# A change to a kernel

A Trainium2 kernel in Tile for eight cores. Each change is traced through the code before it is run; then its result is given, and at the end why.

## The inputs

From the reference program:

~~~python
kernel_name = 'mk_adj_preln_d1_adj_r2_a94aad'
_drawn_inputs = setup_float32
def setup_float32(seed: int=0):
    np.random.seed(seed)
    _w = jnp.asarray
    def _rec_inputs():
        import jax
        import jax.numpy as jnp
        _gk = jax.random.key(0)
        x = 7.22e-05 + 1 * jax.random.normal(jax.random.fold_in(_gk, 1), (8, 1024, 512), jnp.float32)
        _a = jax.random.bernoulli(jax.random.fold_in(_gk, 2), 0.015625, (8, 1024, 1024))
        _a = jnp.logical_or(_a, jnp.swapaxes(_a, -1, -2))
        _a = jnp.logical_or(_a, jnp.eye(1024, dtype=bool))
        _af = _a.astype(jnp.float32)
        _af = _af * jax.random.uniform(jax.random.fold_in(_gk, 3), (8, 1024, 1024), jnp.float32, 0.05, 4.42607)
        adj = _af
        return (x, adj)
    x, adj = _rec_inputs()
    def _L0_gnn_setup():
        import jax, jax.numpy as jnp
        import numpy as np
        NUM_HEADS = 16
        key = jax.random.key(0)
        ks = jax.random.split(key, 7)
        B, N, D = (16, 256, 512)
        return {'x': jax.random.normal(ks[0], (B, N, D), dtype=jnp.float32), 'spatial_encoding': jax.random.normal(ks[1], (B, N, N), dtype=jnp.float32), 'edge_encoding': jax.random.normal(ks[2], (B, N, N), dtype=jnp.float32), 'Wq': jax.random.normal(ks[3], (D, D), dtype=jnp.float32) * D ** (-0.5), 'Wk': jax.random.normal(ks[4], (D, D), dtype=jnp.float32) * D ** (-0.5), 'Wv': jax.random.normal(ks[5], (D, D), dtype=jnp.float32) * D ** (-0.5), 'Wo': jax.random.normal(ks[6], (D, D), dtype=jnp.float32) * D ** (-0.5)}
    _L0_gnn_all = _L0_gnn_setup()
    _L0_gnn_in = {k: v for k, v in _L0_gnn_all.items() if k in ('Wq', 'Wk', 'Wv', 'Wo')}
    del _L0_gnn_all
    return {'x': x, 'adj': adj, 'L0_gnn_Wq': _L0_gnn_in['Wq'], 'L0_gnn_Wk': _L0_gnn_in['Wk'], 'L0_gnn_Wv': _L0_gnn_in['Wv'], 'L0_gnn_Wo': _L0_gnn_in['Wo']}
def setup_float32(seed=0):
    import zlib
    import numpy as np
    out = dict(_drawn_inputs(seed))
    spreads = {}
    factors = {'L0_gnn_Wq': 3.331, 'L0_gnn_Wk': 3.282}
    for name, (base, spread) in spreads.items():
        noise = np.random.default_rng([zlib.crc32(name.encode()), seed]).standard_normal(out[name].shape)
        drawn = base * np.exp(spread * noise) if base else spread * noise
        out[name] = jnp.asarray(drawn.astype(out[name].dtype))
    for name, factor in factors.items():
        out[name] = (out[name] * factor).astype(out[name].dtype)
    return out
def setup_inputs():
    return {k: jnp.asarray(v).astype(jnp.bfloat16) for k, v in setup_float32(0).items()}
~~~

## The kernel

This version passes the check below.

~~~python
from concourse import mybir
import concourse.bass as bass
import concourse.masks as masks
BF = mybir.dt.bfloat16
F32 = mybir.dt.float32
ACTF = mybir.ActivationFunctionType
ALU = mybir.AluOpType
ET_ = mybir.EngineType
N, D, H, HD = 1024, 512, 16, 32
NT = N // 128
KT = D // 128
HG = 4
CH = 256
NCH = N // CH
SCALE = D ** -0.5
EPS = 1e-5
LAG = 5
def input_shard_spec():
    ax = ("core_a", "core_b", "hbm")
    return {"x": (ax, None, None), "adj": (ax, None, None)}
def kernel(tc, ins, outs):
    nc = tc.nc
    x, adj = ins["x"], ins["adj"]
    out = outs[0]
    with (
        tc.sbuf_pool(name="const", bufs=1) as cp,
        tc.sbuf_pool(name="work", bufs=2) as wp,
        tc.sbuf_pool(name="pp", bufs=8) as pp,
        tc.sbuf_pool(name="gat", bufs=2) as gp,
        tc.psum_pool(name="ps_s", bufs=2) as ps_s,
        tc.psum_pool(name="ps_a", bufs=1) as ps_a,
        tc.psum_pool(name="ps_m", bufs=1) as ps_m,
    ):
        xs = cp.tile([128, NT, D], BF, name="xs")
        xr = x[0].rearrange("(t p) d -> p t d", p=128)
        wraw = {nm: cp.tile([128, KT, D], BF, name="raw" + nm) for nm in ("Wk", "Wq", "Wv", "Wo")}
        wr = {nm: ins["L0_gnn_" + nm][:, :].rearrange("(t p) d -> p t d", p=128) for nm in wraw}
        adjs = cp.tile([128, NT, N], BF, name="adjs")
        ar = adj[0].rearrange("(t p) m -> p t m", p=128)
        for i in range(2):
            nc.sync.dma_start(out=xs[:, 2 * i:2 * i + 2, :], in_=xr[:, 2 * i:2 * i + 2, :])
        for nm in ("Wk", "Wq"):
            nc.sync.dma_start(out=wraw[nm][:, 0, :], in_=wr[nm][:, 0, :])
        nc.sync.dma_start(out=xs[:, 4:8, :], in_=xr[:, 4:8, :])
        nc.sync.dma_start(out=adjs[:, 0:2, :], in_=ar[:, 0:2, :])
        nc.sync.dma_start(out=wraw["Wv"][:], in_=wr["Wv"])
        nc.sync.dma_start(out=adjs[:, 2:4, :], in_=ar[:, 2:4, :])
        for nm in ("Wk", "Wq"):
            nc.sync.dma_start(out=wraw[nm][:, 1:4, :], in_=wr[nm][:, 1:4, :])
        for c in (2, 3):
            nc.sync.dma_start(out=adjs[:, 2 * c:2 * c + 2, :], in_=ar[:, 2 * c:2 * c + 2, :])
        nc.sync.dma_start(out=wraw["Wo"][:], in_=wr["Wo"])
        warm = cp.tile([128, 512], BF, name="warm")
        nc.gpsimd.memset(warm[:], 0.0)
        ident = cp.tile([128, 128], BF, name="ident")
        masks.make_identity(nc, ident[:])
        Vx = [cp.tile([128, H, HD + 1], BF, name=f"V{t}") for t in range(NT)]
        for t in range(NT):
            nc.gpsimd.memset(Vx[t][:, :, HD:HD + 1], 1.0)
        hT = [cp.tile([128, KT, 512], BF, name=f"hT{h}") for h in range(2)]
        hn = [cp.tile([128, D], BF, name=f"hn{t}") for t in range(NT)]
        wkq = [cp.tile([128, 2, KT, 128], BF, name=f"wkq{g}") for g in range(HG)]
        wT = {nm: cp.tile([128, KT, D], BF, name="T" + nm) for nm in ("Wv", "Wo")}
        qT = [cp.tile([128, N], BF, name=f"qT{g}") for g in range(HG)]
        kT = [cp.tile([128, N], BF, name=f"kT{g}") for g in range(HG)]
        ET = [cp.tile([128, NT, CH], BF, name=f"ET{c}") for c in range(NCH)]
        with tc.manual_schedule(engines={ET_.PE, ET_.Activation, ET_.DVE}):
            def dummy(n, pool=None, name="misc"):
                p = (pool or ps_m).tile([128, 512], F32, name=name)
                for i in range(n):
                    nc.tensor.matmul(p[:], warm[:, 0:128], warm[:], start=True, stop=True, skip_group_check=True)
            def ln_stats(hf):
                ts = range(hf * 4, hf * 4 + 4)
                st = wp.tile([128, 4, 6], F32, name="st")
                mv = wp.tile([128, 4, 2], F32, name="mv")
                for j, t in enumerate(ts):
                    nc.vector.bn_stats(st[:, j, :], xs[:, t, :])
                for j, t in enumerate(ts):
                    nc.vector.bn_aggr(mv[:, j, :], st[:, j, :])
                ve = wp.tile([128, 4], F32, name="ve")
                nc.vector.tensor_scalar(ve[:], mv[:, :, 1], EPS, None, op0=ALU.add)
                lv = wp.tile([128, 4], F32, name="lv")
                nc.scalar.activation(lv[:], ve[:], ACTF.Ln)
                rs = wp.tile([128, 4], F32, name="rs")
                nc.scalar.activation(rs[:], lv[:], ACTF.Exp, scale=-0.5)
                return mv, rs
            def ln_norm(hf, mv, rs, on_act):
                nb = wp.tile([128, 4], F32, name="nb")
                nc.vector.scalar_tensor_tensor(nb[:], mv[:, :, 0], -1.0, rs[:], op0=ALU.mult, op1=ALU.mult)
                for j in range(4):
                    t = hf * 4 + j
                    if j in on_act:
                        nc.scalar.activation(hn[t][:], xs[:, t, :], ACTF.Identity, bias=nb[:, j:j + 1],
                                             scale=rs[:, j:j + 1])
                    else:
                        nc.vector.tensor_scalar(hn[t][:], xs[:, t, :], rs[:, j:j + 1], nb[:, j:j + 1],
                                                op0=ALU.mult, op1=ALU.add)
            def trans_h(hf, act):
                p = ps_s.tile([128, KT, 512], BF, name="s")
                for j in range(4):
                    for kt in range(KT):
                        nc.tensor.transpose(p[:, kt, j * 128:(j + 1) * 128],
                                            hn[hf * 4 + j][:, kt * 128:(kt + 1) * 128], ident[:])
                if act:
                    nc.scalar.activation(hT[hf][:, 0:2], p[:, 0:2], ACTF.Relu)
                    nc.vector.tensor_scalar(hT[hf][:, 2:4], p[:, 2:4], 0.0, None, op0=ALU.max)
                else:
                    nc.vector.tensor_scalar(hT[hf][:], p[:], 0.0, None, op0=ALU.max)
            def job_kq(g, copy=nc.vector.tensor_copy, pool=(ps_m, "misc")):
                p = {}
                def step(i):
                    if i == 0:
                        p[0] = pool[0].tile([128, 2, KT, 128], BF, name=pool[1])
                    nm = ("Wk", "Wq")[i]
                    for kt in range(KT):
                        nc.tensor.transpose(p[0][:, i, kt, :], wraw[nm][:, g, kt * 128:(kt + 1) * 128], ident[:])
                    if i == 1:
                        copy(wkq[g][:], p[0][:])
                return [lambda i=i: step(i) for i in range(2)]
            def job_trans(nm, kh, pool=(ps_m, "misc")):
                p = {}
                def step(k2):
                    if k2 == 0:
                        p[0] = pool[0].tile([128, 2, 512], BF, name=pool[1])
                    kt = kh * 2 + k2
                    for ot in range(KT):
                        nc.tensor.transpose(p[0][:, k2, ot * 128:(ot + 1) * 128],
                                            wraw[nm][:, ot, kt * 128:(kt + 1) * 128], ident[:])
                    if k2 == 1:
                        nc.vector.tensor_copy(wT[nm][:, kh * 2:kh * 2 + 2, :], p[0][:])
                return [lambda i=i: step(i) for i in range(2)]
            def job_proj(which, g, hf):
                p = {}
                dst = (kT, qT)[which]
                def step(kt):
                    if kt == 0:
                        p[0] = ps_m.tile([128, 512], F32, name="misc")
                    nc.tensor.matmul(p[0][:], wkq[g][:, which, kt, :], hT[hf][:, kt, :],
                                     start=kt == 0, stop=kt == KT - 1)
                    if kt == KT - 1:
                        nc.vector.tensor_copy(dst[g][:, hf * 512:(hf + 1) * 512], p[0][:])
                return [lambda i=i: step(i) for i in range(KT)]
            def job_v(t, pool=(ps_m, "misc")):
                p = {}
                def step(kt):
                    if kt == 0:
                        p[0] = pool[0].tile([128, H, HD], F32, name=pool[1])
                    nc.tensor.matmul(p[0][:], hT[t // 4][:, kt, (t % 4) * 128:(t % 4 + 1) * 128],
                                     wT["Wv"][:, kt, :], start=kt == 0, stop=kt == KT - 1)
                    if kt == KT - 1:
                        nc.vector.tensor_copy(Vx[t][:, :, 0:HD], p[0][:])
                return [lambda i=i: step(i) for i in range(KT)]
            def make_E(c):
                p = ps_s.tile([128, NT, CH], BF, name="s")
                for mt in range(NT):
                    for j in range(2):
                        nc.tensor.transpose(p[:, mt, j * 128:(j + 1) * 128],
                                            adjs[:, 2 * c + j, mt * 128:(mt + 1) * 128], ident[:])
                nc.scalar.activation(ET[c][:], p[:], ACTF.Exp, scale=2.0)
            def run(job):
                for s in job:
                    s()
            dummy(14)
            mv0, rs0 = ln_stats(0)
            ln_norm(0, mv0, rs0, (2, 3))
            mv1, rs1 = ln_stats(1)
            ln_norm(1, mv1, rs1, (1, 2, 3))
            run(job_kq(0, copy=nc.scalar.copy))
            trans_h(0, True)
            p0 = ps_s.tile([128, 2, 512], F32, name="s")
            for w in (0, 1):
                for kt in range(KT):
                    nc.tensor.matmul(p0[:, w, :], wkq[0][:, w, kt, :], hT[0][:, kt, :],
                                     start=kt == 0, stop=kt == KT - 1)
            nc.vector.tensor_copy(kT[0][:, 0:512], p0[:, 0, :])
            nc.scalar.copy(qT[0][:, 0:512], p0[:, 1, :])
            phases = ([(c, 0) for c in range(NCH)] + [(c, g) for g in range(1, HG) for c in (0, 1)]
                      + [(c, g) for c in (2, 3) for g in range(1, HG)])
            tiles = [(c, g, tp, h) for c, g in phases for tp in range(NT // 2) for h in range(4)]
            units = [tiles[i:i + 3] for i in range(0, len(tiles), 3)]
            NU = len(units)
            fill = []
            fill.append([3, job_proj(0, 0, 1)])
            fill.append([4, job_trans("Wv", 0, (ps_a, "po"))])
            fill.append([4, job_trans("Wv", 1)])
            for t, d in zip(range(NT), (5, 5, 6, 6, 7, 7, 8, 8)):
                fill.append([d, job_v(t, (ps_a, "po") if t in (0, 2) else (ps_m, "misc"))])
            fill.append([10, job_proj(1, 0, 1)])
            for g in range(1, HG):
                d = 20 + 10 * (g - 1)
                fill += [[d, job_kq(g)], [d, job_proj(0, g, 0)], [d, job_proj(1, g, 0)], [d, job_proj(0, g, 1)]]
            fill += [[46, job_trans("Wo", 0)], [46, job_trans("Wo", 1)]]
            for g in range(1, HG):
                fill.append([47 + 5 * g, job_proj(1, g, 1)])
            E_AT = {1: 0, 4: 1, 9: 2, 14: 3}
            state = {"P": {}, "po": None, "oT": {}, "frac": 0.0}
            def do_S(u):
                ps = ps_s.tile([128, 3, 2, CH], F32, name="s")
                n = len(units[u])
                for k in range(2):
                    for j, (c, g, tp, h) in enumerate(units[u]):
                        mt = tp * 2 + k
                        nc.tensor.matmul(ps[:, j, k, :], kT[g][h * 32:(h + 1) * 32, mt * 128:(mt + 1) * 128],
                                         qT[g][h * 32:(h + 1) * 32, c * CH:(c + 1) * CH],
                                         start=k == 0, stop=k == 1, skip_group_check=True)
                P = pp.tile([128, 3, 2, CH], BF, name="P")
                nc.scalar.activation(P[:, 0:n], ps[:, 0:n], ACTF.Exp, scale=SCALE)
                state["P"][u] = P
            def do_mult(u):
                P = state["P"][u]
                eng = nc.gpsimd if (u % 4 == 3 and u < NU - 3) else nc.vector
                j = 0
                while j < len(units[u]):
                    c, g, tp, h = units[u][j]
                    e = j
                    while e < len(units[u]) and units[u][e][:3] == (c, g, tp):
                        e += 1
                    eb = ET[c][:, 2 * tp:2 * tp + 2, :]
                    if e - j > 1:
                        eb = eb.unsqueeze(1).to_broadcast([128, e - j, 2, CH])
                        eng.tensor_tensor(P[:, j:e], P[:, j:e], eb, op=ALU.mult)
                    else:
                        eng.tensor_tensor(P[:, j], P[:, j], eb, op=ALU.mult)
                    j = e
            av = [(u, j) for u in range(NU) for j in range(len(units[u]))]
            def do_AV(it):
                left = 4
                while av and left and av[0][0] + LAG <= it:
                    u, j = av.pop(0)
                    left -= 1
                    P = state["P"][u]
                    c, g, tp, h = units[u][j]
                    if tp == 0 and h == 0:
                        state["po"] = ps_a.tile([128, 2, 4, HD + 1], F32, name="po")
                    po = state["po"]
                    for k in range(2):
                        mt = tp * 2 + k
                        for nt in range(2):
                            nc.tensor.matmul(po[:, nt, h, :], P[:, j, k, nt * 128:(nt + 1) * 128],
                                             Vx[mt][:, g * 4 + h, :],
                                             start=(mt == 0 and h == 0 and nt == 0),
                                             stop=(mt == NT - 1 and h == 3 and nt == 1),
                                             skip_group_check=True)
                    if tp == NT // 2 - 1 and h == 3:
                        end_phase(c, g)
                        break
            def end_phase(c, g):
                po = state["po"]
                rec = wp.tile([128, 2, 4], F32, name="rec")
                nc.vector.reciprocal(rec[:], po[:, :, :, HD])
                on = wp.tile([128, 2, 4, HD], BF, name="on")
                nc.vector.tensor_tensor(on[:], po[:, :, :, 0:HD],
                                        rec[:].unsqueeze(3).to_broadcast([128, 2, 4, HD]), op=ALU.mult)
                add_front([lambda: phase_T(c, g, on)])
            def add_front(job):
                at = 1 if fill and len(fill[0]) == 3 else 0
                fill.insert(at, [0, job])
            def phase_T(c, g, on):
                p = ps_m.tile([128, 2, 128], BF, name="misc")
                for nt in range(2):
                    nc.tensor.transpose(p[:, nt, :], on[:, nt].rearrange("p h d -> p (h d)"), ident[:])
                oT = cp.tile([128, 2, 128], BF, name=f"oT{c}{g}")
                nc.vector.tensor_copy(oT[:], p[:])
                state["oT"][c, g] = oT
                if g == HG - 1:
                    oTs = {k: state["oT"].pop((c, k)) for k in range(HG)}
                    y = wp.tile([128, 2, D], BF, name="y")
                    at = 1 if fill and len(fill[0]) == 3 else 0
                    fill[at:at] = [[state["it"] + 4, job_out(c, nt, oTs, y)] for nt in range(2)]
            def job_out(c, nt, oTs, y):
                p = {}
                def step(g):
                    if g == 0:
                        p[0] = ps_m.tile([128, 512], F32, name="misc")
                    nc.tensor.matmul(p[0][:], oTs[g][:, nt, :], wT["Wo"][:, g, :],
                                     start=g == 0, stop=g == HG - 1)
                    if g == HG - 1:
                        nc.vector.tensor_tensor(y[:, nt, :], p[0][:], xs[:, c * 2 + nt, :], op=ALU.add)
                        if nt == 1:
                            exchange(c, y)
                return [lambda i=i: step(i) for i in range(HG)]
            def exchange(c, y):
                every = gp.tile([128, 8, 2, D], BF, name="every")
                with tc.collective(replica_groups=[list(range(8))], shared_outs=[every[:]], sems=1) as cc:
                    (recv,) = cc.sems
                    inc = cc.remote_dma_broadcast_einops(every[:], y[:], remote_sem=recv,
                                                         repeat="R p t d -> S p R t d")
                    cc.wait_inc(recv, inc, acquire=[every[:]])
                for r in range(8):
                    nc.sync.dma_start(out=out[r, c * CH:(c + 1) * CH].rearrange("(t p) d -> p t d", p=128),
                                      in_=every[:, r])
            def one_step():
                job = fill[0]
                if len(job) == 2:
                    job.append(True)
                s = job[1].pop(0)
                if not job[1]:
                    fill.pop(0)
                s()
            def run_fill(it):
                need, total = 0.0, 0
                for job in fill:
                    total += len(job[1])
                    need = max(need, total / max(1, job[0] - it))
                if fill and fill[0][0] == 0:
                    need += 1
                state["frac"] += need
                n = 0
                while state["frac"] >= 1 and fill:
                    one_step()
                    n += 1
                    state["frac"] -= 1
                if not fill:
                    state["frac"] = 0.0
                return n
            it = 0
            while it < NU or av or fill:
                state["it"] = it
                if it < NU:
                    do_S(it)
                if it == 0:
                    trans_h(1, False)
                if it in E_AT:
                    make_E(E_AT[it])
                do_AV(it)
                if it <= NU:
                    n = run_fill(it)
                else:
                    while fill:
                        one_step()
                if 0 < it <= NU:
                    do_mult(it - 1)
                it += 1
~~~

## The check

Each version is built for the chip and then run in the instruction-level simulator with its race detector on. The run must end, and the outputs must be finite and agree with the reference within bounds. A version can fail by a data race, a semaphore race, a deadlock, NaN or inf, wrong values, a read of memory that it has not written, or a refusal by the build. The simulator fills memory that was never written with NaN and refuses most reads of bytes that still belong to an earlier tile. Tile gives a tile its slot at its first write; tiles of one tag take their slots in the order in which the code first writes them, while other ready work may be reordered; a deadlock over slots is found when the kernel is built. The race detector takes semaphore waits and drains, with what follows from them, as order. Queue order serves between TensorE's matmuls and transposes, except in the row-tile case below; on another engine it does not order a compute instruction's write after an earlier compute instruction's read, whatever the distance. It also counts as data races, when nothing orders them, two engines on one PSUM bank and 32-partition quadrant, reads included; two matmuls from different row tiles of one tiling mode into one bank and quadrant; and two Pool instructions in which different Q7 cores both read or both write the same 16 partitions, the cores being counted from each operand's start partition. A wait on an engine's compute instruction covers its earlier compute instructions. Most reads of SBUF or PSUM bytes last written under another tensor's name are refused, padding included.

## Change 1, to the kernel above

~~~diff
--- before.py
+++ after.py
@@ -15,6 +15,7 @@
 SCALE = D ** -0.5
 EPS = 1e-5
 LAG = 5
+FIRST_AV = 7
 def input_shard_spec():
     ax = ("core_a", "core_b", "hbm")
     return {"x": (ax, None, None), "adj": (ax, None, None)}
@@ -69,22 +70,23 @@
                 p = (pool or ps_m).tile([128, 512], F32, name=name)
                 for i in range(n):
                     nc.tensor.matmul(p[:], warm[:, 0:128], warm[:], start=True, stop=True, skip_group_check=True)
+            sts = [cp.tile([128, 4, 6], F32, name=f"st{hf}") for hf in range(2)]
+            def bn(t):
+                nc.vector.bn_stats(sts[t // 4][:, t % 4, :], xs[:, t, :])
             def ln_stats(hf):
                 ts = range(hf * 4, hf * 4 + 4)
-                st = wp.tile([128, 4, 6], F32, name="st")
+                st = sts[hf]
                 mv = wp.tile([128, 4, 2], F32, name="mv")
-                for j, t in enumerate(ts):
-                    nc.vector.bn_stats(st[:, j, :], xs[:, t, :])
                 for j, t in enumerate(ts):
                     nc.vector.bn_aggr(mv[:, j, :], st[:, j, :])
                 ve = wp.tile([128, 4], F32, name="ve")
                 nc.vector.tensor_scalar(ve[:], mv[:, :, 1], EPS, None, op0=ALU.add)
-                lv = wp.tile([128, 4], F32, name="lv")
-                nc.scalar.activation(lv[:], ve[:], ACTF.Ln)
+                sd = wp.tile([128, 4], F32, name="sd")
+                nc.scalar.activation(sd[:], ve[:], ACTF.Sqrt)
                 rs = wp.tile([128, 4], F32, name="rs")
-                nc.scalar.activation(rs[:], lv[:], ACTF.Exp, scale=-0.5)
+                nc.vector.reciprocal(rs[:], sd[:])
                 return mv, rs
-            def ln_norm(hf, mv, rs, on_act):
+            def ln_norm(hf, mv, rs, on_act, on_pool):
                 nb = wp.tile([128, 4], F32, name="nb")
                 nc.vector.scalar_tensor_tensor(nb[:], mv[:, :, 0], -1.0, rs[:], op0=ALU.mult, op1=ALU.mult)
                 for j in range(4):
@@ -93,8 +95,9 @@
                         nc.scalar.activation(hn[t][:], xs[:, t, :], ACTF.Identity, bias=nb[:, j:j + 1],
                                              scale=rs[:, j:j + 1])
                     else:
-                        nc.vector.tensor_scalar(hn[t][:], xs[:, t, :], rs[:, j:j + 1], nb[:, j:j + 1],
-                                                op0=ALU.mult, op1=ALU.add)
+                        eng = nc.gpsimd if j in on_pool else nc.vector
+                        eng.tensor_scalar(hn[t][:], xs[:, t, :], rs[:, j:j + 1], nb[:, j:j + 1],
+                                          op0=ALU.mult, op1=ALU.add)
             def trans_h(hf, act):
                 p = ps_s.tile([128, KT, 512], BF, name="s")
                 for j in range(4):
@@ -106,22 +109,26 @@
                     nc.vector.tensor_scalar(hT[hf][:, 2:4], p[:, 2:4], 0.0, None, op0=ALU.max)
                 else:
                     nc.vector.tensor_scalar(hT[hf][:], p[:], 0.0, None, op0=ALU.max)
-            def job_kq(g, copy=nc.vector.tensor_copy, pool=(ps_m, "misc")):
+            bank = {"pool": (ps_m, "misc")}
+            def bank_tile(shape, dt):
+                pool, name = bank["pool"]
+                return pool.tile(shape, dt, name=name)
+            def job_kq(g, copy=nc.vector.tensor_copy):
                 p = {}
                 def step(i):
                     if i == 0:
-                        p[0] = pool[0].tile([128, 2, KT, 128], BF, name=pool[1])
+                        p[0] = bank_tile([128, 2, KT, 128], BF)
                     nm = ("Wk", "Wq")[i]
                     for kt in range(KT):
                         nc.tensor.transpose(p[0][:, i, kt, :], wraw[nm][:, g, kt * 128:(kt + 1) * 128], ident[:])
                     if i == 1:
                         copy(wkq[g][:], p[0][:])
                 return [lambda i=i: step(i) for i in range(2)]
-            def job_trans(nm, kh, pool=(ps_m, "misc")):
+            def job_trans(nm, kh):
                 p = {}
                 def step(k2):
                     if k2 == 0:
-                        p[0] = pool[0].tile([128, 2, 512], BF, name=pool[1])
+                        p[0] = bank_tile([128, 2, 512], BF)
                     kt = kh * 2 + k2
                     for ot in range(KT):
                         nc.tensor.transpose(p[0][:, k2, ot * 128:(ot + 1) * 128],
@@ -134,17 +141,17 @@
                 dst = (kT, qT)[which]
                 def step(kt):
                     if kt == 0:
-                        p[0] = ps_m.tile([128, 512], F32, name="misc")
+                        p[0] = bank_tile([128, 512], F32)
                     nc.tensor.matmul(p[0][:], wkq[g][:, which, kt, :], hT[hf][:, kt, :],
                                      start=kt == 0, stop=kt == KT - 1)
                     if kt == KT - 1:
                         nc.vector.tensor_copy(dst[g][:, hf * 512:(hf + 1) * 512], p[0][:])
                 return [lambda i=i: step(i) for i in range(KT)]
-            def job_v(t, pool=(ps_m, "misc")):
+            def job_v(t):
                 p = {}
                 def step(kt):
                     if kt == 0:
-                        p[0] = pool[0].tile([128, H, HD], F32, name=pool[1])
+                        p[0] = bank_tile([128, H, HD], F32)
                     nc.tensor.matmul(p[0][:], hT[t // 4][:, kt, (t % 4) * 128:(t % 4 + 1) * 128],
                                      wT["Wv"][:, kt, :], start=kt == 0, stop=kt == KT - 1)
                     if kt == KT - 1:
@@ -160,39 +167,44 @@
             def run(job):
                 for s in job:
                     s()
-            dummy(14)
+            dummy(8)
+            for t in range(4):
+                bn(t)
             mv0, rs0 = ln_stats(0)
-            ln_norm(0, mv0, rs0, (2, 3))
+            run(job_kq(0, copy=nc.scalar.copy))
+            ln_norm(0, mv0, rs0, (2,), (3,))
+            bn(4)
+            dummy(3, ps_a, "po")
+            trans_h(0, True)
+            for t in range(5, 8):
+                bn(t)
             mv1, rs1 = ln_stats(1)
-            ln_norm(1, mv1, rs1, (1, 2, 3))
-            run(job_kq(0, copy=nc.scalar.copy))
-            trans_h(0, True)
             p0 = ps_s.tile([128, 2, 512], F32, name="s")
             for w in (0, 1):
                 for kt in range(KT):
                     nc.tensor.matmul(p0[:, w, :], wkq[0][:, w, kt, :], hT[0][:, kt, :],
                                      start=kt == 0, stop=kt == KT - 1)
-            nc.vector.tensor_copy(kT[0][:, 0:512], p0[:, 0, :])
+            nc.scalar.copy(kT[0][:, 0:512], p0[:, 0, :])
             nc.scalar.copy(qT[0][:, 0:512], p0[:, 1, :])
+            ln_norm(1, mv1, rs1, (), (3,))
             phases = ([(c, 0) for c in range(NCH)] + [(c, g) for g in range(1, HG) for c in (0, 1)]
                       + [(c, g) for c in (2, 3) for g in range(1, HG)])
             tiles = [(c, g, tp, h) for c, g in phases for tp in range(NT // 2) for h in range(4)]
             units = [tiles[i:i + 3] for i in range(0, len(tiles), 3)]
             NU = len(units)
             fill = []
-            fill.append([3, job_proj(0, 0, 1)])
-            fill.append([4, job_trans("Wv", 0, (ps_a, "po"))])
-            fill.append([4, job_trans("Wv", 1)])
-            for t, d in zip(range(NT), (5, 5, 6, 6, 7, 7, 8, 8)):
-                fill.append([d, job_v(t, (ps_a, "po") if t in (0, 2) else (ps_m, "misc"))])
-            fill.append([10, job_proj(1, 0, 1)])
+            fill.append([2, job_proj(0, 0, 1)])
+            fill += [[4, job_trans("Wv", 0)], [5, job_trans("Wv", 1)]]
+            for t, d in zip(range(NT), (6, 7, 7, 8, 9, 10, 11, 11)):
+                fill.append([d, job_v(t)])
+            fill.append([11, job_proj(1, 0, 1)])
             for g in range(1, HG):
                 d = 20 + 10 * (g - 1)
                 fill += [[d, job_kq(g)], [d, job_proj(0, g, 0)], [d, job_proj(1, g, 0)], [d, job_proj(0, g, 1)]]
             fill += [[46, job_trans("Wo", 0)], [46, job_trans("Wo", 1)]]
             for g in range(1, HG):
                 fill.append([47 + 5 * g, job_proj(1, g, 1)])
-            E_AT = {1: 0, 4: 1, 9: 2, 14: 3}
+            E_AT = {1: 0, 5: 1, 9: 2, 14: 3}
             state = {"P": {}, "po": None, "oT": {}, "frac": 0.0}
             def do_S(u):
                 ps = ps_s.tile([128, 3, 2, CH], F32, name="s")
@@ -225,7 +237,7 @@
             av = [(u, j) for u in range(NU) for j in range(len(units[u]))]
             def do_AV(it):
                 left = 4
-                while av and left and av[0][0] + LAG <= it:
+                while av and left and max(av[0][0] + LAG, FIRST_AV) <= it:
                     u, j = av.pop(0)
                     left -= 1
                     P = state["P"][u]
@@ -256,7 +268,7 @@
                 at = 1 if fill and len(fill[0]) == 3 else 0
                 fill.insert(at, [0, job])
             def phase_T(c, g, on):
-                p = ps_m.tile([128, 2, 128], BF, name="misc")
+                p = bank_tile([128, 2, 128], BF)
                 for nt in range(2):
                     nc.tensor.transpose(p[:, nt, :], on[:, nt].rearrange("p h d -> p (h d)"), ident[:])
                 oT = cp.tile([128, 2, 128], BF, name=f"oT{c}{g}")
@@ -271,7 +283,7 @@
                 p = {}
                 def step(g):
                     if g == 0:
-                        p[0] = ps_m.tile([128, 512], F32, name="misc")
+                        p[0] = bank_tile([128, 512], F32)
                     nc.tensor.matmul(p[0][:], oTs[g][:, nt, :], wT["Wo"][:, g, :],
                                      start=g == 0, stop=g == HG - 1)
                     if g == HG - 1:
@@ -289,45 +301,54 @@
                 for r in range(8):
                     nc.sync.dma_start(out=out[r, c * CH:(c + 1) * CH].rearrange("(t p) d -> p t d", p=128),
                                       in_=every[:, r])
-            def one_step():
+            banks = [(ps_m, "misc"), (ps_a, "po")]
+            ended = {"misc": -1, "po": -1}
+            def pick_bank(it):
+                for b in banks[:2 if it < FIRST_AV - 1 else 1]:
+                    if ended[b[1]] < it:
+                        return b
+                return None
+            def one_step(it, force=False):
                 job = fill[0]
                 if len(job) == 2:
-                    job.append(True)
+                    b = pick_bank(it) or (banks[0] if force else None)
+                    if b is None:
+                        return False
+                    bank["pool"] = b
+                    job.append(b[1])
                 s = job[1].pop(0)
                 if not job[1]:
                     fill.pop(0)
+                    ended[job[2]] = it
                 s()
+                return True
             def run_fill(it):
                 need, total = 0.0, 0
                 for job in fill:
                     total += len(job[1])
                     need = max(need, total / max(1, job[0] - it))
-                if fill and fill[0][0] == 0:
-                    need += 1
-                state["frac"] += need
-                n = 0
+                state["frac"] = min(state["frac"] + need, 8)
                 while state["frac"] >= 1 and fill:
-                    one_step()
-                    n += 1
+                    if not one_step(it):
+                        break
                     state["frac"] -= 1
                 if not fill:
                     state["frac"] = 0.0
-                return n
             it = 0
             while it < NU or av or fill:
                 state["it"] = it
                 if it < NU:
                     do_S(it)
-                if it == 0:
+                if it == 1:
                     trans_h(1, False)
                 if it in E_AT:
                     make_E(E_AT[it])
                 do_AV(it)
                 if it <= NU:
-                    n = run_fill(it)
+                    run_fill(it)
                 else:
                     while fill:
-                        one_step()
+                        one_step(it, True)
                 if 0 < it <= NU:
                     do_mult(it - 1)
                 it += 1
~~~

### Trace

1. The diff, hunk by hunk:
- `FIRST_AV = 7`: a new constant, used by `do_AV` and `pick_bank`.
- `sts`, `bn(t)`, `ln_stats`: statistics go to const tiles `st0`/`st1`; Ln and Exp become Sqrt plus a VectorE reciprocal; tag `lv` becomes `sd`.
- `ln_norm`: gains `on_pool`, so some `hn[t]` are written by GpSimd.
- `bank`/`bank_tile`: the jobs take their PSUM tile from `ps_m`/"misc" or `ps_a`/"po", chosen when the job starts.
- Prologue: reordered; 8 + 3 dummies; `kT[0][:, 0:512]` is copied by ScalarE; `ln_norm(1)` comes last.
- `fill`: new deadlines: K projection 2, Wv 4 and 5, V 6 to 11, Q projection 11 (was 10).
- `E_AT`: chunk 1 moves from step 4 to 5.
- `do_AV`: nothing before step 7.
- `phase_T`, `job_out`: use `bank_tile`.
- `pick_bank`, `one_step`, `run_fill`: unless `force` is set, a bank is reusable only in a step later than the one in which its last job ended; `frac` is capped at 8.
- Main loop: `trans_h(1, False)` moves from `it == 0` to `it == 1`.

2. Statistics. `bn(t)` writes `sts[t // 4][:, t % 4, :]` for t = 0..3 before `ln_stats(0)`, then t = 4 and 5..7 before `ln_stats(1)`. All four rows are written under their own names before `bn_aggr`. Variance plus 1e-5 is positive, and Sqrt followed by a VectorE reciprocal is the form the Trainium skill's ScalarE page names for rsqrt. The `bn_aggr` loop closes this.

3. Operands of the Pool normalisation. `eng.tensor_scalar(hn[t][:], xs[:, t, :], rs..., nb...)` touches SBUF only, so the no-PSUM rule for GpSimd holds. It reads and writes with operands starting at partition 0, so each core stays on its own 16 partitions. `trans_h` reads `hn[3]` and `hn[7]` later, through tracked tiles.

4. Prologue PSUM. `dummy(8)` takes misc; `job_kq(0)` takes misc afterwards with the default `bank["pool"]`. `dummy(3, ps_a, "po")` takes po, and nothing of it is used later. `trans_h(0)` and `p0` use the two "s" slots; `do_S(0)` takes the slot of `trans_h(0)`, whose readers are already issued. `wkq[0]`, `hT[0]`, the first half of `kT[0]` and that of `qT[0]` are all written. Question: who has written `hT[1]` at this point? Nobody; its only writer is `trans_h(1, False)`, now at `it == 1`.

5. First trip, it = 0. `do_S(0)` covers tiles 0 to 2, c = 0, tp = 0: first halves only, written. `trans_h` is skipped, `E_AT` has no 0, and `do_AV` does nothing. `run_fill(0)` then runs because `it <= NU`. Cumulative steps over deadlines: K 4/2 = 2; V0 12/6 = 2; V3 24/8 = 3; V7 40/11 = 3.64; Q 44/11 = 4; group 1 58/20 = 2.9. So `need` = 4, and `frac = min(0 + 4, 8)` = 4.

6. Can a guard stop the steps at it = 0? `pick_bank(0)` sees `ended["misc"]` = -1 < 0 and returns misc, so `one_step` proceeds. The first job is `job_proj(0, 0, 1)`: `which` = 0, g = 0, hf = 1. Its four steps issue `nc.tensor.matmul(p[0][:], wkq[0][:, 0, kt, :], hT[1][:, kt, :], ...)` for kt = 0..3, then copy to `kT[0][:, 512:1024]`. All four are traced at it = 0. The writer of `hT[1]` is traced at it = 1, after them. PE is under the manual schedule, so its order is the written one, and a later write cannot supply an earlier read. These matmuls read a tile with no earlier write under any name. Before the change, `trans_h(1, False)` at it = 0 stood ahead of `run_fill` and supplied it.

7. Later fill trips, for deadlock on po.
- it = 1: remaining through Q is 40/10 = 4; Wv 0 runs in misc (2 steps) and Wv 1 in po (2 steps).
- it = 2: 36/9 = 4; V0 in misc.
- it = 3: 32/8 = 4; V1.
- it = 4: 28/7 = 4; V2.
- it = 5: 24/6 = 4; V3.
- it = 6: 20/5 = 4; V4, misc only.

Each job starts and ends within its step, so po has no open job when `do_AV(7)` takes it. No slot cycle arises here.

8. V readiness. it = 7 runs V5, it = 8 V6, it = 9 V7. `do_AV` takes four tiles a step: at it = 7 mt 0 and 1, at 8 mt 2 and 3, at 9 mt 4 and 5, at 10 mt 6 and 7. Every `Vx[mt]` is written before its read; `max(av[0][0] + LAG, FIRST_AV)` gives that lead.

9. Q readiness. The second half of `qT[0]` is first needed for c = 2, which begins at tile 32. `units[10]` is tiles 30, 31, 32, so `do_S(10)` reads `qT[0][0:32, 512:768]`. The Q job is next in line only at `run_fill(10)`, after `do_S(10)`. Moreover, `do_AV(10)` ends phase 0 and puts `phase_T` at the front; that job ends in misc at it = 10, so `pick_bank(10)` returns None and Q slips to it = 11. This is a second read before the write, later than the first.

10. E and P. `make_E(1)` at it = 5 precedes `do_mult(5)` at it = 6, whose unit 5 holds tile 16, the first of c = 1. That is in time. The probability pool keeps 8 slots; unit 0's P is last read at it = 7, when `do_S(7)` takes the eighth slot, so no cycle shows there.

11. Weighing. The first fault is certain on every schedule: four PE matmuls at it = 0 read all of `hT[1]` before any writer exists in program order. The unwritten `qT[0]` half at it = 10 is of the same kind. The fault itself is a read of memory never written. The forecast is G.

Verdict before the run: it reads memory that it has not written, or goes out of bounds (chance of passing: 3 in 100).

### Result

The version read memory that it had not written, or went out of bounds.

~~~text
concourse.bass_interp.WorkerFailure: Worker process crashed during simulation: 1 (exit code 1), 2 (exit code 1), 3 (exit code 1), 4 (exit code 1), 5 (exit code 1), 6 (exit code 1), 7 (exit code 1), 8 (exit code 1)
Worker 1 raised RuntimeError: Attempt to read data for sbuf tensor hT1_158 (id: 23) accessed memory that's uninitialized
(The other workers' errors are in this exception's `raised`, and on stderr.)
~~~

## Trying a fix

Step 6 found this fault: `hT1_158` in the message is `hT[1]`, read by the K projection at `it` = 0. Step 9's late second half of `qT[0]` would come next. Filling must start at `it` = 1, and due jobs must get a bank.

~~~diff
--- before.py
+++ after.py
@@ -196,7 +196,7 @@
             fill.append([2, job_proj(0, 0, 1)])
             fill += [[4, job_trans("Wv", 0)], [5, job_trans("Wv", 1)]]
-            for t, d in zip(range(NT), (6, 7, 7, 8, 9, 10, 11, 11)):
+            for t, d in zip(range(NT), (6, 7, 7, 8, 8, 9, 10, 10)):
                 fill.append([d, job_v(t)])
-            fill.append([11, job_proj(1, 0, 1)])
+            fill.append([10, job_proj(1, 0, 1)])
             for g in range(1, HG):
                 d = 20 + 10 * (g - 1)
@@ -312,5 +312,5 @@
                 job = fill[0]
                 if len(job) == 2:
-                    b = pick_bank(it) or (banks[0] if force else None)
+                    b = pick_bank(it) or (banks[0] if force or job[0] <= it + 1 else None)
                     if b is None:
                         return False
@@ -346,5 +346,6 @@
                 do_AV(it)
                 if it <= NU:
-                    run_fill(it)
+                    if it > 0:
+                        run_fill(it)
                 else:
                     while fill:
~~~

K runs at 1, after `trans_h(1, False)` and before `do_S(2)`. V0 to V3 end by 5, V4 to V7 at 6 to 9. At 9 the last V job and the due Q job take exactly the capped 8 steps, so `do_S(10)` finds `qT[0]` written. The forced misc bank is never open, and po is free from 6. The exact fit to the cap and later group deadlines are the remaining risk, a small one. Chance of passing: 88 in 100.

The patched version passed the check.

The run confirms that the patched version no longer reads `hT[1]` too early and that `qT[0]` is ready; it was not run on a chip. The patch cures both faults. It gives up filling at `it` = 0 and, for due jobs, the wait for a later step before misc is reused, `phase_T` with deadline 0 included. Restoring `it == 0` for `trans_h` would mend only the first. The retimed deadlines and the forced bank were not tested alone.

## Why change 1 failed

Bytes must be written before they are read; the rule comes from the check's statement. In the first kernel `trans_h(1, False)` stood before `run_fill(0)` in trip 0 and protected these lines, and the Q projection had deadline 10 with no bank rule to hold it back. The late `qT[0]` half falls under the same rule.

A chip would be harmed too (not run): the matmuls come first in program order and would project stale SBUF bytes into `kT[0][:, 512:1024]`, which nothing writes again.

The trace in hindsight. The forecast was right. Steps 5 and 6 decided it. Step 2 is false where it says "Sqrt followed by a VectorE reciprocal is the form the Trainium skill's ScalarE page names": that page gives the reciprocal first, then a `Sqrt` ACTIVATE. The values are mathematically equal, so nothing turned on it.

Step 9's second fault recounts, but no run reached it, since the failing run stopped at the first. In the patched version the Q job has deadline 10, and `job[0] <= it + 1` lets it start in misc at `it` = 9 behind V7, so it is traced before `do_S(10)`.

To carry over. When a producer is moved to a later trip of a software-pipelined loop, compute which filler jobs the scheduler issues in the trips before it, and check that none reads the producer's tile.
